# A change to a kernel

A Trainium2 kernel in raw Bass. Each change is traced through the code before it is run; then its result is given, and at the end why.

## The inputs

From the reference program:

~~~python
kernel_name = 'mk_vit_tower_cls_d4_tok_img256_r4_ffa447'
~~~

The reference program's inputs, by name, type and shape:

~~~text
x: float32 [2, 64, 128, 64]
cls_tok: float32 [1, 1, 64]
L0_tok_W: float32 [64, 1152]
L0_attn_x_mix: float32 [6, 64]
L0_attn_W_r: float32 [64, 64]
L0_attn_W_k: float32 [64, 64]
L0_attn_W_v: float32 [64, 64]
L0_attn_W_o: float32 [64, 64]
L0_attn_A_w: float32 [64, 64]
L0_attn_B_w: float32 [64, 64]
L0_attn_b_w: float32 [64]
L0_attn_A_a: float32 [64, 64]
L0_attn_B_a: float32 [64, 64]
L0_attn_b_a: float32 [64]
L0_attn_A_g: float32 [64, 128]
L0_attn_B_g: float32 [128, 64]
L0_attn_k_k: float32 [64]
L0_attn_k_a: float32 [64]
L0_attn_r_k: float32 [64]
L0_attn_gn_w: float32 [64]
L0_attn_gn_b: float32 [64]
L0_ffn_attention_mask: float32 [8, 1, 1, 1024]
L0_ffn_wr: float32 [64, 1]
L0_ffn_br: float32 [1]
L0_ffn_w1: float32 [64, 256]
L0_ffn_b1: float32 [256]
L0_ffn_w2: float32 [256, 64]
L0_ffn_b2: float32 [64]
L1_attn_Wq: float32 [64, 64]
L1_attn_bq: float32 [64]
L1_attn_Wk: float32 [64, 64]
L1_attn_bk: float32 [64]
L1_attn_Wv: float32 [64, 64]
L1_attn_bv: float32 [64]
L1_ffn_ln1_w: float32 [64]
L1_ffn_ln2_w: float32 [64]
L1_ffn_wq: float32 [64, 64]
L1_ffn_wk: float32 [32, 64]
L1_ffn_wv: float32 [32, 64]
L1_ffn_wo: float32 [64, 64]
L1_ffn_router_w: float32 [8, 64]
L1_ffn_w1: float32 [8, 170, 64]
L1_ffn_w2: float32 [8, 64, 170]
L1_ffn_w3: float32 [8, 170, 64]
L2_attn_w_qkv: float32 [192, 64]
L2_attn_w_proj: float32 [64, 64]
L2_attn_qn_w: float32 [2]
L2_attn_kn_w: float32 [2]
L2_ffn_router_w: float32 [32, 64]
L2_ffn_router_b: float32 [32]
L2_ffn_W1: float32 [32, 64, 16]
L2_ffn_b1: float32 [32, 16]
L2_ffn_W2: float32 [32, 16, 64]
L2_ffn_b2: float32 [32, 64]
L3_attn_wq: float32 [512, 65]
L3_attn_wv: float32 [512, 65]
L3_attn_wk: float32 [8, 64]
L3_attn_fanout_w: float32 [64, 65]
L3_attn_a2a: int32 [255]
L3_ffn_gate_w: float32 [64, 8]
L3_ffn_gate_b: float32 [8]
L3_ffn_w1: float32 [8, 64, 256]
L3_ffn_b1: float32 [8, 256]
L3_ffn_w2: float32 [8, 256, 64]
L3_ffn_b2: float32 [8, 64]
~~~

## The kernel

This version passes the check below. Parts that the changes do not touch are left out, as marked.

~~~python
from contextlib import ExitStack
import numpy as np
import concourse.bass as bass
from concourse import mybir
ALU = mybir.AluOpType
ACT = mybir.ActivationFunctionType
F32 = mybir.dt.float32
I32 = mybir.dt.int32
BF16 = mybir.dt.bfloat16
AX = mybir.AxisListType
B = 2
D = 64
SEQ = 1025
P = 114
NT = 9
T = B * NT
PADSEQ = P * NT
COLS = B * PADSEQ
# ... lines 19 to 24 stand in the diff
PATTERN = ("DAPDADADDPDADADA", "DAPDADAPDADADPDA", "DAPDADADDPDADADA", "DAPDADAPDADADPDA")
class Chain:
    def __init__(self, eng, sem):
        self.eng, self.sem, self.n = eng, sem, 0
    def __call__(self, ins):
        self.n += 1
        ins.then_inc(self.sem, 1)
        self.eng.wait_ge(self.sem, self.n)
def constants():
    c = {}
    ident = np.eye(128, dtype=np.float32)
# ... lines 36 to 38 left out
    for slot in range(18):
# ... lines 40 to 73 left out
    c["c_rope"] = np.ascontiguousarray(rope.reshape(NT, P, 2, 16).transpose(1, 2, 0, 3)).astype(np.float32)
    c["c_negmask"] = np.where(t > s, np.float32(-1e30), np.float32(0))
    e = np.arange(8)
    c["c_before8"] = np.tile((e[None, :] < e[:, None]).astype(np.float32).reshape(1, 8, 8), (P, 1, 1))
    c["c_causal"] = (t >= s).astype(np.float32)
    c["c_keep"] = np.triu(np.ones((128, 128), np.float32))
# ... lines 80 to 85 stand in the diff
    c["c_half"] = np.stack([half == 0, half == 1], 1).astype(np.float32)
    win = np.zeros((128, 2, 47), np.float32)
    for i in range(2):
        win[:64, i, 15] = 1.0 + i
# ... lines 90 to 92 left out
    own = ((np.arange(128)[:, None] // 64) == half[None, :])
# ... lines 94 to 100 left out
def bc(ap, n):
    return ap.unsqueeze(1).to_broadcast([ap.shape[0], n, ap.shape[1]])
def bcl(ap, w):
    return ap.unsqueeze(2).to_broadcast([ap.shape[0], ap.shape[1], w])
class Core:
    def __init__(self, nc, A, ctx):
        self.nc, self.A, self.ctx = nc, A, ctx
        self.ps = ctx.enter_context(nc.psum_tensor("ps", [128, 8, 512], F32))
        self.h = self.sb("h", [P, T, D])
        self.ident = self.sb("ident", [128, 128])
        self.written = nc.alloc_semaphore(name="out_written")
        self.sems = []
    def sb(self, name, shape, dt=F32, ctx=None):
        return (ctx or self.ctx).enter_context(self.nc.sbuf_tensor(name, shape, dt))
    def sem(self, name):
        self.sems.append(self.nc.alloc_semaphore(name=name))
        return self.sems[-1]
# ... lines 118 to 120 left out
            def _(pool):
                self.nc.clear_and_free_semaphores(self.sems)
        self.sems = []
def row(ap, n):
    return ap.unsqueeze(0).to_broadcast([n, ap.shape[0]])
def transposes(nc, K, src, rows, cols, done, free=None):
# ... lines 127 to 135 left out
        ins = nc.tensor.transpose(K.ps[:, u // 3, (u % 3) * P:(u % 3 + 1) * P],
                                  x[:, 2 * u:2 * u + 2, :].rearrange("p a b -> p (a b)"), K.ident[0:P, 0:P])
        if u % 3 == 2:
            ins.then_inc(done, 1)
def layernorm_dve(nc, dve, link, x, out, tmp, st, var_ready, std_ready, eps=1e-5):
# ... lines 141 to 150 left out
def root_act(nc, act, st, var_ready, std_ready, n=1):
    act.wait_ge(var_ready, n)
    nc.scalar.activation(st[:, 2, :], st[:, 1, :], ACT.Sqrt).then_inc(std_ready, 1)
def stage_embed(nc, K, A):
    with ExitStack() as ctx:
        sb = lambda n, s: K.sb("em_" + n, s, ctx=ctx)
        sem = lambda n: K.sem("em_" + n)
# ... lines 158 to 162 left out
        XT = sb("XT", [128, COLS])
# ... lines 164 to 166 left out
        emb_ps, emb_sb, tr_ps, edge_ok = sem("emb_ps"), sem("emb_sb"), sem("tr_ps"), sem("edge_ok")
        h_ok = sem("h_ok")
        ps = K.ps
        x = A["x"]
        with nc.Block() as block:
            @block.sync
            def _(sp):
                W = A["L0_tok_W"].rearrange("(a g) (s c) -> g s a c", g=4, c=64)
# ... lines 175 to 213 left out
            def _(pe):
# ... lines 215 to 220 left out
                def turn(g):
                    for j in range(3):
                        t = 3 * g + j
                        ins = nc.tensor.matmul(ps[0:P, g % 3, j * 64:(j + 1) * 64], XT[:, t * P:(t + 1) * P], id2[:],
                                               start=True, stop=True)
                    ins.then_inc(tr_ps, 1)
                pe.wait_ge(wc_sb, 2)
                for b in range(2):
                    pe.wait_ge(x_in[b], 32)
                    pe.wait_ge(pad_ok, b + 1)
                    for l in range(16):
                        for half in range(2):
                            rows = slice(64 * half, 64 * half + 64)
# ... lines 234 to 248 left out
def stage_rwkv(nc, K, A):
    outer = ExitStack()
    with outer:
        sb = lambda n, s: K.sb("rw_" + n, s, ctx=outer)
        TM = sb("TM", [P, T, 384])
        pre = dict(rows=sb("rows", [P, 5, 64]), rel=sb("rel", [P, 2, P]), sums=sb("sums", [P, 2]),
                   mask4=sb("mask4", [P, 4, P]), half=sb("half", [P, 8, 64]),
                   scaled_in=K.sem("rw_scaled_in"), chunks_in=K.sem("rw_chunks_in"))
# ... lines 257 to 270 left out
        sb = lambda n, s: K.sb("rp_" + n, s, ctx=ctx)
        sem = lambda n: K.sem("rp_" + n)
        ps, ident = K.ps, K.ident
        x2 = sb("x2", [P, T, 128])
        tmp = sb("tmp", [P, T, 64])
        st = sb("st", [P, 4, T])
        S = sb("S", [128, 2, PADSEQ + 1])
# ... lines 278 to 284 left out
        chain, var_ready, std_ready, x_ready, x_twice = (sem("chain"), sem("var"), sem("std"), sem("x"), sem("x_twice"))
        tr_ps, s_top, s_bot = sem("tr_ps"), sem("s_top"), sem("s_bottom")
# ... lines 287 to 310 left out
            def _(pool):
                nc.gpsimd.memset(BB[:], 0.0).then_inc(z_ok, 1)
                pool.wait_ge(z_ok, 1)
                nc.gpsimd.memset(S[64:128, :, 0:1], 0.0).then_inc(z_ok, 1)
                pool.wait_ge(z_ok, 2)
                pool.wait_ge(x_ready, 1)
                nc.gpsimd.tensor_copy(x2[:, :, 64:128], x2[:, :, 0:64]).then_inc(x_twice, 1)
# ... lines 318 to 390 left out
        sb = lambda n, s: K.sb("rs_" + n, s, ctx=ctx)
        sem = lambda n: K.sem("rs_" + n)
        ps, ident = K.ps, K.ident
        rows, rel, sums, c_in = pre["rows"], pre["rel"], pre["sums"], pre["scaled_in"]
        Bt, Kt = BK[:, :, 0], BK[:, :, 1]
        kk = sb("kk", [P, T, 64])
        tmp = sb("tmp", [P, T, 64])
# ... lines 398 to 405 left out
        st = sb("st", [P, 4, T])
        lm = sb("lm", [128, NT, 2])
        chain, achain = sem("chain"), sem("achain")
        w_bias, a_bias, gated, nsq, nroot, cum_ps = (sem("w_bias"), sem("a_bias"), sem("gated"), sem("nsq"),
                                                     sem("nroot"), sem("cum_ps"))
        e_ok, scaled, tr_ps, tr_sb, lm_ps = sem("exps"), sem("scaled"), sem("tr_ps"), sem("tr_sb"), sem("lm_ps")
# ... lines 412 to 447 left out
            def _(pool):
                pool.wait_ge(c_in, 112)
                nc.gpsimd.tensor_tensor(TM[:, :, A_], TM[:, :, A_], bc(rows[:, 1], T), ALU.add).then_inc(a_bias, 1)
                pool.wait_ge(scaled, 1)
                nc.gpsimd.tensor_copy(KK2[:, :, 1], KK).then_inc(kk_twice, 1)
# ... lines 453 to 498 left out
        sb = lambda n, s: K.sb("rc_" + n, s, ctx=ctx)
        ps, ident = K.ps, K.ident
        sem = lambda n: K.sem("rc_" + n)
# ... lines 502 to 614 left out
                def _(act):
                    for n in range(N):
                        act.wait_ge(t1_ps, n + 1)
                        if n >= GRPS:
                            act.wait_ge(dx_ps, n - GRPS + 1)
                        h = slice(0, P) if n < LAST else HIGH
                        nc.scalar.copy(flat(T1[h, n % GRPS]), ps[h, n % 4, 0:128]).then_inc(t1_sb, 1)
# ... lines 622 to 764 left out
        sb = lambda n, s: K.sb("ro_" + n, s, ctx=ctx)
        sem = lambda n: K.sem("ro_" + n)
        ps = K.ps
        tmp = sb("tmp", [P, T, 64])
        on = sb("on", [P, T, 64])
        st = sb("st", [P, 4, T])
# ... lines 771 to 774 left out
        c_in, chain, var_ready, std_ready = sem("c_in"), sem("chain"), sem("var"), sem("std")
        o_ok, tr_ps, tr_sb, y_ps = sem("o_ok"), sem("tr_ps"), sem("tr_sb"), sem("y_ps")
        with nc.Block() as block:
            @block.sync
            def _(sp):
                sp.dma_start(gn[:, 0, :], row(A["L0_attn_gn_w"], P)).then_inc(c_in, 16)
                sp.dma_start(gn[:, 1, :], row(A["L0_attn_gn_b"], P)).then_inc(c_in, 16)
                sp.wait_ge(z_ok, 1)
                for k in range(2):
                    sp.dma_start(Wo2[64 * k:64 * k + 64, 64 * k:64 * k + 64], A["L0_attn_W_o"]).then_inc(c_in, 16)
            @block.gpsimd
            def _(pool):
                nc.gpsimd.memset(Wo2[:], 0.0).then_inc(z_ok, 1)
# ... lines 788 to 803 left out
            def _(act):
                root_act(nc, act, st[:], var_ready, std_ready)
                for q in range(3):
                    act.wait_ge(tr_ps, q + 1)
                    nc.scalar.copy(OT[:, q], ps[:, q, 0:GRP]).then_inc(tr_sb, 1)
# ... lines 809 to 819 left out
def stage_depths(nc, K, A):
# ... lines 821 to 823 left out
    PAIRS = T // 2
    with ExitStack() as ctx:
        sb = lambda n, s: K.sb("md_" + n, s, ctx=ctx)
        sem = lambda n: K.sem("md_" + n)
        ps = K.ps
        xn, tmp, st = sb("xn", [P, T, 64]), sb("tmp", [P, T, 64]), sb("st", [P, 4, T])
        wr = sb("wr", [P, 64])
        br = sb("br", [P, 1])
        before = sb("before", [P, P])
        w1, w2 = sb("w1", [128, 256]), sb("w2", [128, 2, 64])
        b1, b2 = sb("b1", [128, 2]), sb("b2", [128, 1])
# ... lines 835 to 840 left out
        XT = sb("XT", [128, PAIRS * P])
        HT = sb("HT", [128, 2, 2, PAIRS * P])
        YT = sb("YT", [128, PAIRS * P])
        c_in, chain, var_ready, std_ready = sem("c_in"), sem("chain"), sem("var"), sem("std")
        x_ok, w_ok, tr_ps, tr_sb, row_ps, row_sb = (sem("x_ok"), sem("w_ok"), sem("tr_ps"), sem("tr_sb"),
                                                    sem("row_ps"), sem("row_sb"))
# ... lines 847 to 989 left out
    H = 8
    with ExitStack() as ctx:
        sb = lambda n, s: K.sb("la_" + n, s, ctx=ctx)
        sem = lambda n: K.sem("la_" + n)
        ps = K.ps
        xn, tmp, st = sb("xn", [P, T, 64]), sb("tmp", [P, T, 64]), sb("st", [P, 4, T])
        Win = sb("Win", [64, 3, 64])
        WT = sb("WT", [65, 192])
        XT = sb("XT", [65, COLS])
        XE = sb("XE", [65, B, 128])
# ... lines 1000 to 1017 left out
        c_in, chain, var_ready, std_ready = sem("c_in"), sem("chain"), sem("var"), sem("std")
        x_ok, wt_ps, wt_sb, tr_ps, tr_sb = sem("x_ok"), sem("wt_ps"), sem("wt_sb"), sem("tr_ps"), sem("tr_sb")
# ... lines 1020 to 1025 left out
        qd_ok, qe_ok, q_ok, stored, loaded = sem("qd_ok"), sem("qe_ok"), sem("q_ok"), sem("stored"), sem("loaded")
# ... lines 1027 to 1241 left out
def rms_dve(nc, dve, link, x, out, tmp, st, wrow, var_ready, std_ready, eps=1e-6):
# ... lines 1243 to 1249 left out
def stage_gqa(nc, K, A):
    with ExitStack() as ctx:
        x2 = K.sb("gq_x", [P, T, 64], ctx=ctx)
        W = ExpertWeights(K, ctx)
        gqa_attention(nc, K, A, x2, W)
        moe_top2(nc, K, A, x2, W)
class ExpertWeights:
    NE, FF = 8, 170
    HID = NE * FF
    NCH = -(-HID // 128)
    def __init__(self, K, ctx):
        self.rows = [min(128, self.HID - 128 * c) for c in range(self.NCH)]
        HID, NCH = self.HID, self.NCH
        self.wp = K.sb("ew_wp", [128, 3, 2, HID], BF16, ctx=ctx)
        self.w2T = K.sb("ew_w2T", [128, NCH, 64], ctx=ctx)
        self.rT = K.sb("ew_rT", [64, 8], ctx=ctx)
        self.in_, self.turned, self.copied, self.split = (K.sem("ew_in"), K.sem("ew_turned"), K.sem("ew_copied"),
                                                          K.sem("ew_split"))
    def inputs(self, K, ctx):
        HID, NCH = self.HID, self.NCH
# ... lines 1270 to 1295 left out
        sb = lambda n, s, dt=F32: K.sb("ga_" + n, s, dt, ctx=ctx)
        sem = lambda n: K.sem("ga_" + n)
        ps = K.ps
        xh, tmp, st, st2 = sb("xh", [P, T, 64]), sb("tmp", [P, T, 64]), sb("st", [P, 4, T]), sb("st2", [P, 4, T])
# ... lines 1300 to 1303 left out
        XT = sb("XT", [128, 3, GRP])
# ... lines 1305 to 1310 left out
        c_in, chain, var_ready, std_ready = sem("c_in"), sem("chain"), sem("var"), sem("std")
        x_ok, wt_ps, wt_sb, tr_ps, tr_sb = sem("x_ok"), sem("wt_ps"), sem("wt_sb"), sem("tr_ps"), sem("tr_sb")
# ... lines 1313 to 1438 left out
def gqa_maxima(nc, K, A, Q6, QT, KT, W):
    NH = 4
    with ExitStack() as ctx:
        sb = lambda n, s, dt=F32: K.sb("gm_" + n, s, dt, ctx=ctx)
        sem = lambda n: K.sem("gm_" + n)
        ps = K.ps
# ... lines 1445 to 1450 left out
        c_in, z_ok, chain, s_ps, max_ok, aug_ok, t_ps, t_act, t_dve = (
            sem("c_in"), sem("zeros"), sem("chain"), sem("s_ps"), sem("max_ok"), sem("aug_ok"), sem("t_ps"),
            sem("t_act"), sem("t_dve"))
# ... lines 1454 to 1466 left out
            def _(sp):
                sp.dma_start(neg[:], A["c_negmask"]).then_inc(c_in, 16)
# ... lines 1469 to 1591 left out
        sb = lambda n, s, dt=F32: K.sb("gt_" + n, s, dt, ctx=ctx)
# ... lines 1593 to 1604 left out
            def _(pool):
                for n, (b, c, j, hp) in enumerate(units):
                    if j >= 3 * c:
                        pool.wait_ge(exp_ok, n + 1)
                        d = PT[:, n % 4, :, 0:P]
                        nc.gpsimd.affine_select(out=d, in_=d, compare_op=ALU.is_ge, fill=0.0, base=0,
                                                pattern=[[0, 2], [1, P]], channel_multiplier=-1).then_inc(mask_ok, 1)
# ... lines 1612 to 1732 left out
            def _(sp):
                sp.dma_start(lnw[:], row(A["L1_ffn_ln2_w"], P)).then_inc(c_in, 16)
                sp.dma_start(before8[:], A["c_before8"]).then_inc(c_in, 16)
                sp.dma_start(exf[:], A["c_expand"]).then_inc(c_in, 16)
            @block.gpsimd
            def _(pool):
                link = Chain(pool, pch)
                link(nc.gpsimd.memset(lp[:], 0.0))
                pool.wait_ge(c_in, 48)
                link(nc.gpsimd.tensor_copy(ex[:], exf[:]))
# ... lines 1743 to 1787 left out
                def back(g):
                    dve.wait_ge(bk_ps, g + 1)
                    hh = K.h[:, 3 * g:3 * g + 3].rearrange("p a b -> p (a b)")
                    tt(hh, ps[0:P, 7, 0:192], hh, ALU.add).then_inc(bk_ok, 1)
# ... lines 1792 to 1818 left out
                def out(g):
                    act.wait_ge(dn_ps, (g + 1) * NCH)
                    if g >= 2:
                        act.wait_ge(bk_ps, g - 1)
                    nc.scalar.copy(OT[:, g % 2], ps[:, 6, 0:GRP]).then_inc(dn_sb, 1)
# ... lines 1824 to 1928 left out
            def _(sp):
                sp.dma_start(W3[:], A["L2_attn_w_qkv"].rearrange("(a o) d -> o a d", a=3)).then_inc(c_in, 16)
                sp.dma_start(wp[:], A["L2_attn_w_proj"]).then_inc(c_in, 16)
                sp.dma_start(qkw[:, 0], row(A["L2_attn_qn_w"], 128)).then_inc(c_in, 16)
                sp.dma_start(qkw[:, 1], row(A["L2_attn_kn_w"], 128)).then_inc(c_in, 16)
            @block.gpsimd
            def _(pool):
                nc.gpsimd.memset(zero[:], 0.0).then_inc(zero_ok, 1)
                nc.gpsimd.memset(V1[:], 1.0).then_inc(ones_ok, 1)
# ... lines 1938 to 2099 left out
            def _(sp):
                sp.dma_start(keep[:], A["c_keep"]).then_inc(c_in, 16)
# ... lines 2102 to 2283 left out
            def _(act):
                for g in range(4):
                    act.wait_ge(yt_ps, g + 1)
                    nc.scalar.copy(YT[:, g // 2, 512 * (g % 2):512 * (g % 2) + 512], ps[0:64, g, :]).then_inc(yt_sb, 1)
            @block.vector
            def _(dve):
                nc.vector.memset(YT[:, :, SEQ:PADSEQ], 0.0).then_inc(last_sb, 1)
                dve.wait_ge(last_ps, 1)
                nc.vector.tensor_copy(YT[:, :, SEQ - 1], ps[0:64, 4, 0:2]).then_inc(last_sb, 1)
                for g in range(NG):
                    dve.wait_ge(o_ps, g + 1)
                    hh = K.h[:, 3 * g:3 * g + 3, :].rearrange("p a b -> p (a b)")
                    nc.vector.tensor_tensor(hh, ps[0:P, (5 + g) % 8, 0:192], hh, ALU.add)
def routed(nc, K, A, pre, E, FF, names, capacity):
    BIG = 1e30
    HID = E * FF
    NCH = HID // 128
    rw, rb, w1n, b1n, w2n, b2n = names
    XR = 96
    RING = 8
    with ExitStack() as ctx:
# ... lines 2305 to 2328 left out
        if capacity:
# ... lines 2330 to 2332 left out
            yy, mk, cst = sb("yy", [P, 2, 192]), sb("mk", [P, 2, 192], mybir.dt.uint32), sb("cst", [P, 3, 192])
            e_ok, le_ok, oh_ok, cum_ps = sem("e_ok"), sem("le_ok"), sem("oh_ok"), sem("cum_ps")
        N = NG * NCH
        n_in = 9 if not capacity else 11
        with nc.Block() as block:
# ... lines 2338 to 2357 left out
            def _(pool):
                nc.gpsimd.memset(xo[:, :, 64:XR], 0.0).then_inc(z_ok, 1)
                pool.wait_ge(z_ok, 1)
                nc.gpsimd.memset(W1[64:XR], 0.0).then_inc(z_ok, 1)
                pool.wait_ge(z_ok, 2)
                nc.gpsimd.memset(b2[64:XR], 0.0).then_inc(z_ok, 1)
            @block.vector
            def _(dve):
# ... lines 2366 to 2411 left out
                def back(g):
                    dve.wait_ge(bk_ps, g + 1)
                    s = slice(3 * g, 3 * g + 3)
                    hh = K.h[:, s].rearrange("p a b -> p (a b)")
# ... lines 2416 to 2423 left out
                    FMAX = 3.4028234663852886e38
# ... lines 2425 to 2458 left out
                def out(g):
                    act.wait_ge(dn_ps, (g + 1) * NCH)
                    act.wait_ge(bk_ok, g) if g else None
                    nc.scalar.copy(OT[:, g % 2], ps[:, 4 + g % 2, 0:GRP]).then_inc(dn_sb, 1)
# ... lines 2463 to 2473 left out
            def _(pe):
# ... lines 2475 to 2477 left out
                if not capacity:
                    nc.tensor.transpose(ps[0:64, 6, 0:E], rin[:], K.ident[0:E, 0:E]).then_inc(rw_ps, 1)
                    pe.wait_ge(rw_sb, 1)
                pe.wait_ge(tr_sb, NG)
# ... lines 2482 to 2485 left out
                ins.then_inc(lg_ps, 1)
                pe.wait_ge(one_ok, 1)
                pe.wait_ge(z_ok, 3)
                transposes(nc, K, lambda t: xo[:, t, :], P, XR, xo_ps)
                if capacity:
                    pe.wait_ge(oh_ok, 2)
                    k2 = key[:].rearrange("p t e -> p (t e)")
                    nc.tensor.matmul(ps[0:P, 6, 0:T * E], tri[:], k2, start=True, stop=True)
                    nc.tensor.matmul(ps[0:P, 7, 0:T * E], onesP[:], k2, start=True, stop=True).then_inc(cum_ps, 1)
                pe.wait_ge(w1_ok, 1)
                pe.wait_ge(xo_sb, NG)
                def down(n):
                    g, c = n // NCH, n % NCH
                    pe.wait_ge(re_dve if n % 2 else re_act, n // 2 + 1)
                    if c == 0 and g >= 2:
                        pe.wait_ge(dn_sb, g - 1)
# ... lines 2502 to 2504 left out
                    nc.tensor.matmul(o, W2[:, c], H[:, n % RING], start=(c == 1), stop=(c >= NCH - 2)).then_inc(dn_ps, 1)
                def turn(g):
                    pe.wait_ge(dn_sb, g + 1)
# ... lines 2508 to 2513 left out
                for n in range(N + 2):
                    if n < N:
                        g, c = n // NCH, n % NCH
                        if n >= 4:
                            pe.wait_ge(re_dve if n % 2 else re_act, (n - 4) // 2 + 1)
                        nc.tensor.matmul(ps[:, n % 4, 0:GRP], W1[:, c * 128:(c + 1) * 128],
                                         XT[:, g * GRP:(g + 1) * GRP], start=True, stop=True).then_inc(up_ps, 1)
                    if n % 2 and n >= 3:
                        down(n - 3)
                        down(n - 2)
                        if (n - 2) % NCH == NCH - 1 and (n - 2) // NCH:
                            turn((n - 2) // NCH - 1)
# ... lines 2526 to 2537 stand in the diff
        SelT = sb("SelT", [128, 2, PADSEQ])
        fT = sb("fT", [65, 64])
        acc = sb("acc", [128, B, 2, 64])
        with ExitStack() as inner:
            si = lambda n, s, dt=F32: K.sb("di_" + n, s, dt, ctx=inner)
            QH = si("QH", [128, 8, SELP])
            KH, NK = si("KH", [128, 8, SELP]), si("NK", [128, 8, SELP])
            VR = si("VR", [128, B, 4, 8, 65])
# ... lines 2546 to 2552 stand in the diff
        sem = lambda n: K.sem("dp_" + n)
        ps = K.ps
        tmp, st = sb("tmp", [P, T, 64]), sb("st", [P, 4, T])
        ai, ci = sb("ai", [P, NSEL], I32), sb("ci", [128, 2], I32)
# ... lines 2557 to 2569 left out
        c_in, z_ok, chain, var_ready, std_ready = sem("c_in"), sem("zeros"), sem("chain"), sem("var"), sem("std")
        x_ok, sel_ok, w_ps, w_sb, g_ps, g_sb, xd_ok = (sem("x_ok"), sem("sel_ok"), sem("w_ps"), sem("w_sb"),
                                                       sem("g_ps"), sem("g_sb"), sem("xd_ok"))
        q_ps, q_sb, v_ps, v_sb, ks_ps = sem("q_ps"), sem("q_sb"), sem("v_ps"), sem("v_sb"), sem("ks_ps")
        with nc.Block() as block:
            @block.sync
            def _(sp):
                sp.dma_start(ai[:], row(A["L3_attn_a2a"], P)).then_inc(c_in, 16)
                sp.dma_start(ci[:, 0:1], A["L3_attn_a2a"][0:128].unsqueeze(1)).then_inc(c_in, 16)
                sp.dma_start(ci[0:127, 1:2], A["L3_attn_a2a"][128:NSEL].unsqueeze(1)).then_inc(c_in, 16)
                sp.dma_start(tok[:], A["c_token"]).then_inc(c_in, 16)
                sp.dma_start(tokrow[:], row(A["c_tokenrow"], 128)).then_inc(c_in, 16)
# ... lines 2582 to 2592 left out
            def _(pool):
                nc.gpsimd.memset(XG1[64:65], 1.0).then_inc(z_ok, 1)
                pool.wait_ge(z_ok, 1)
                nc.gpsimd.memset(XG1[64:65, :, NSEL:SELP], 0.0).then_inc(z_ok, 1)
            @block.vector
            def _(dve):
# ... lines 2599 to 2601 left out
                nc.vector.tensor_copy(xn[:, :, 64:128], xn[:, :, 0:64]).then_inc(x_ok, 1)
# ... lines 2603 to 2686 left out
def distance_attend(nc, K, A, QH, KH, NK, VR, KS, acc):
# ... lines 2688 to 2695 left out
    with ExitStack() as ctx:
# ... lines 2697 to 2704 left out
        c_in, qa_ok, red_ps, exp_ok, av_ps, av_sb, chain = (
# ... lines 2706 to 2708 left out
        with nc.Block() as block:
            @block.sync
            def _(sp):
                sp.dma_start(win[:], A["c_window"]).then_inc(c_in, 16)
                sp.dma_start(own[:], A["c_own"]).then_inc(c_in, 16)
# ... lines 2714 to 2746 left out
            def _(act):
                def exps(e):
# ... lines 2749 to 2751 left out
                    nc.scalar.activation(PP[:, e % 8], ps[:, e % 4, 0:SELP], ACT.Exp, scale=-0.125,
                                         bias=KS[:, e // 16, e % 4, e // 4 % 4:e // 4 % 4 + 1]).then_inc(exp_ok, 1)
                for n, (u, k, m) in enumerate(groups):
# ... lines 2755 to 2757 left out
                    if by[n] == "A":
                        if n >= RING:
                            act.wait_ge(red_ps, n - RING + 1)
                        for q in range(keys(k, m)):
                            s = 64 * k + 16 * q + m
                            ins = nc.scalar.activation(AD[:, n % RING, q], QA[:, u % 2], ACT.Abs,
                                                       bias=NK[:, u, s:s + 1])
# ... lines 2765 to 2780 left out
            def _(pe):
# ... lines 2782 to 2793 left out
                for n, (u, k, m) in enumerate(groups):
                    e = 4 * u + k
                    if m == 0:
                        if e >= 4:
                            pe.wait_ge(exp_ok, e - 3)
                        nc.tensor.matmul(ps[:, e % 4, 0:SELP], own[:, k], QH[:, u], start=True, stop=False,
                                         skip_group_check=True)
# ... lines 2801 to 2807 left out
                    for q in range(keys(k, m)):
                        last = m == (14 if (k, q) == (3, 3) else 15)
                        ins = nc.tensor.matmul(ps[32 * q:32 * q + 32, e % 4, 0:SELP], w, AD[:, n % RING, q],
                                               start=False, stop=last, skip_group_check=True)
                    ins.then_inc(red_ps, 1)
# ... lines 2813 to 2819 stand in the diff
        ps = K.ps
        sig, y = sb("sig", [P, T, 64]), sb("y", [P, T, 64])
        YT = sb("YT", [65, COLS])
        s_ps, sig_ok, y_ok, tr_ps, tr_sb, o_ps, one_ok = (sem("s_ps"), sem("sig_ok"), sem("y_ok"), sem("tr_ps"),
                                                          sem("tr_sb"), sem("o_ps"), sem("one_ok"))
        x_ok = sem("x_ok")
        flat = lambda a, g: a[:, 3 * g:3 * g + 3].rearrange("p a b -> p (a b)")
        with nc.Block() as block:
# ... lines 2828 to 2833 stand in the diff
                    for t in range(3 * g, 3 * g + 3):
                        i = (t % NT) * P
                        for k in range(2):
                            ins = nc.tensor.matmul(ps[0:P, g, (t % 3) * 64:(t % 3) * 64 + 64], SelT[:, k, i:i + P],
                                                   acc[:, t // NT, k], start=(k == 0), stop=(k == 1))
                    ins.then_inc(s_ps, 1)
                pe.wait_ge(y_ok, NG)
                transposes(nc, K, lambda t: y[:, t], P, 64, tr_ps)
                pe.wait_ge(one_ok, 1)
                for g in range(NG):
                    pe.wait_ge(tr_sb, g + 1)
# ... lines 2845 to 2850 left out
            def _(act):
                for g in range(NG):
                    act.wait_ge(s_ps, g + 1)
                    nc.scalar.activation(flat(sig, g), ps[0:P, g, 0:192], ACT.Sigmoid, scale=1.702).then_inc(sig_ok, 1)
                for g in range(NG):
                    act.wait_ge(tr_ps, g + 1)
                    nc.scalar.copy(YT[0:64, g * GRP:(g + 1) * GRP], ps[0:64, g, 0:GRP]).then_inc(tr_sb, 1)
            @block.vector
            def _(dve):
                nc.vector.tensor_tensor(K.h[:], K.h[:], xn[:, :, 0:64], ALU.add).then_inc(x_ok, 1)
                for g in range(NG):
                    dve.wait_ge(sig_ok, g + 1)
                    nc.vector.tensor_tensor(flat(y, g), ps[0:P, g, 0:192], flat(sig, g), ALU.mult).then_inc(y_ok, 1)
                dve.wait_ge(x_ok, 1)
# ... lines 2865 to 2872 stand in the diff
        for stage in stages:
            stage(nc, K, A)
            if stage in (stage_linear, stage_pairs):
                K.recycle_semaphores()
        written = K.written
        with nc.Block() as block:
            @block.sync
            def _(sp):
                for b in range(B):
                    sp.dma_start(out[b, 0:8 * P, :].rearrange("(t p) d -> p t d", p=P),
                                 K.h[:, b * NT:b * NT + 8, :]).then_inc(written, 16)
                    sp.dma_start(out[b, 8 * P:SEQ, :], K.h[0:P - 1, b * NT + 8, :]).then_inc(written, 16)
                sp.wait_ge(written, 64)
# ... lines 2886 to 2900 left out
~~~

## The check

Each version is built for the chip and then run in the instruction-level simulator with its race detector on. The run must end, and the outputs must be finite and agree with the reference within bounds. A version can fail by a data race, a semaphore race, a deadlock, NaN or inf, wrong values, a read of memory that it has not written, or a refusal by the build. The simulator fills memory that was never written with NaN and refuses most reads of bytes that still belong to an earlier tile. The race detector takes semaphore waits and drains, with what follows from them, as order. Queue order serves between TensorE's matmuls and transposes, except in the row-tile case below; on another engine it does not order a compute instruction's write after an earlier compute instruction's read, whatever the distance. It also counts as data races, when nothing orders them, two engines on one PSUM bank and 32-partition quadrant, reads included; two matmuls from different row tiles of one tiling mode into one bank and quadrant; and two Pool instructions in which different Q7 cores both read or both write the same 16 partitions, the cores being counted from each operand's start partition. A wait on an engine's compute instruction covers its earlier compute instructions. Most reads of SBUF or PSUM bytes last written under another tensor's name are refused, padding included.

## Change 1, to the kernel above

~~~diff
--- before.py
+++ after.py
@@ -19,6 +19,7 @@
 GRP = 3 * P
 NG = T // 3
 LAST = P - 2
+SLOTS = 336
 DECAY = -0.6065306597126334
 MID = 56
 LEVELS = (2, 4, 8, 16, 32)
@@ -80,6 +81,9 @@
     for n in (8, 32):
         c[f"c_eye{n}"] = np.eye(n, dtype=np.float32)
         c[f"c_first{n}"] = np.tile(np.arange(n, 0, -1, dtype=np.float32)[None, :], (P, 1))
+    slot = np.arange(8, dtype=np.float32) * SLOTS - 1
+    c["c_slot"] = np.tile(slot[None, :], (P, 1)).astype(np.float32)
+    c["c_dump"] = (8 * SLOTS + np.arange(T, dtype=np.float32)[None, :] * P + np.arange(P)[:, None]).astype(np.float32)
     c["c_token"] = np.ascontiguousarray(np.arange(PADSEQ, dtype=np.float32).reshape(NT, P).T)
     c["c_tokenrow"] = np.arange(PADSEQ, dtype=np.float32)
     half = (np.arange(128) // 16) % 2
@@ -2526,12 +2530,371 @@
                 turn(NG - 1)
 def stage_switch(nc, K, A):
     routed(nc, K, A, "sw_", 32, 16, ["L2_ffn_" + n for n in ("router_w", "router_b", "W1", "b1", "W2", "b2")], None)
-def stage_capacity(nc, K, A):
-    slots = -(-5 * B * SEQ // (4 * 8))
-    routed(nc, K, A, "cp_", 8, 256, ["L3_ffn_" + n for n in ("gate_w", "gate_b", "w1", "b1", "w2", "b2")], slots)
+class CapacityInputs:
+    E, FF, HALF, PARTS_ = 8, 256, 4, 3
+    def __init__(self, nc, K, ctx):
+        sb = lambda n, s, dt=F32: K.sb("ci_" + n, s, dt, ctx=ctx)
+        E, HALF = self.E, self.HALF
+        self.ROWS = E * SLOTS + T * P
+        self.xbuf = nc.dram_tensor("cp_xbuf", [self.ROWS, 64], F32, kind="Internal").ap()
+        self.ybuf = nc.dram_tensor("cp_ybuf", [self.ROWS, 64], F32, kind="Internal").ap()
+        self.gate, self.rbias, self.first = sb("gate", [128, E]), sb("rbias", [P, E]), sb("first", [P, E])
+        self.tri, self.onesP, self.rmask = sb("tri", [P, P]), sb("onesP", [P, P]), sb("rmask", [P, 1])
+        self.slot, self.dump = sb("slot", [P, E]), sb("dump", [P, T])
+        self.W1, self.W2 = sb("W1", [128, HALF, self.FF]), sb("W2", [128, 2 * E, 64])
+        self.b1in, self.b2in = sb("b1in", [2 * E, 128]), sb("b2in", [HALF, 128])
+        self.zero = sb("zero", [128, 24 * 64])
+        self.cst = sb("cst", [P, 3, 192])
+        self.small_in, self.weights_in, self.zero_ok, self.zeroed = (K.sem("ci_small"), K.sem("ci_weights"),
+                                                                     K.sem("ci_zero"), K.sem("ci_zeroed"))
+        self.filled = K.sem("ci_filled")
+    def load(self, sp, A):
+        E, HALF, ROWS = self.E, self.HALF, self.ROWS
+        for h in range(2):
+            sp.dma_start(self.gate[64 * h:64 * h + 64], A["L3_ffn_gate_w"]).then_inc(self.small_in, 16)
+        sp.dma_start(self.rbias[:], row(A["L3_ffn_gate_b"], P)).then_inc(self.small_in, 16)
+        sp.dma_start(self.first[:], A["c_first8"]).then_inc(self.small_in, 16)
+        sp.dma_start(self.tri[:], A["c_causal"]).then_inc(self.small_in, 16)
+        sp.dma_start(self.rmask[:], A["c_rowmask"]).then_inc(self.small_in, 16)
+        sp.dma_start(self.slot[:], A["c_slot"]).then_inc(self.small_in, 16)
+        sp.dma_start(self.dump[:], A["c_dump"]).then_inc(self.small_in, 16)
+        sp.dma_start(self.b1in[:], A["L3_ffn_b1"].rearrange("e (j p) -> (e j) p", j=2)).then_inc(self.small_in, 16)
+        for h in range(2):
+            sp.dma_start(self.b2in[:, 64 * h:64 * h + 64], A["L3_ffn_b2"][HALF * h:HALF * h + HALF]
+                         ).then_inc(self.small_in, 16)
+        sp.wait_ge(self.zero_ok, 1)
+        sp.dma_start(self.xbuf[0:E * SLOTS].rearrange("(p k) d -> p (k d)", p=128),
+                     self.zero[:, 0:E * SLOTS // 128 * 64]).then_inc(self.zeroed, 16)
+        sp.dma_start(self.ybuf[E * SLOTS:ROWS].rearrange("(p k) d -> p (k d)", p=P),
+                     self.zero[0:P, 0:T * 64]).then_inc(self.zeroed, 16)
+        for h in range(2):
+            sp.dma_start(self.W1[64 * h:64 * h + 64], A["L3_ffn_w1"][HALF * h:HALF * h + HALF].rearrange(
+                "e d f -> d e f")).then_inc(self.weights_in, 16)
+        sp.dma_start(self.W2[:], A["L3_ffn_w2"].rearrange("e f d -> (e f) d").rearrange("(c p) d -> p c d", p=128)
+                     ).then_inc(self.weights_in, 16)
+    def fill(self, nc, pool):
+        nc.gpsimd.memset(self.zero[:], 0.0).then_inc(self.zero_ok, 1)
+        pool.wait_ge(self.zero_ok, 1)
+        nc.gpsimd.memset(self.onesP[:], 1.0).then_inc(self.filled, 1)
+        for k, v in enumerate((1e4, -1e4, 0.0)):
+            pool.wait_ge(self.filled, k + 1)
+            nc.gpsimd.memset(self.cst[:, k], v).then_inc(self.filled, 1)
+def stage_capacity(nc, K, A, C):
+    E, HALF, PARTS_, ROWS = C.E, C.HALF, C.PARTS_, C.ROWS
+    CAP = -(-5 * B * SEQ // (4 * 8))
+    TILE = SLOTS // PARTS_
+    SIX = 6
+    TURNS = [slice(3 * g, 3 * g + 3) for g in range(5)] + [slice(15, 17), slice(17, 18)]
+    with ExitStack() as ctx:
+        sb = lambda n, s, dt=F32: K.sb("cp_" + n, s, dt, ctx=ctx)
+        sem = lambda n: K.sem("cp_" + n)
+        ps = K.ps
+        xo, tmp, st = sb("xo", [P, T, 64]), sb("tmp", [P, T, 64]), sb("st", [P, 4, T])
+        bT = sb("bT", [128, 2 * E + HALF])
+        XT = sb("XT", [128, T // 2 * P])
+        lg, key, pos, run = sb("lg", [P, T, E]), sb("key", [P, T, E]), sb("pos", [P, T, E]), sb("run", [P, T, E])
+        s1 = sb("s1", [P, 8, T])
+        idx = sb("idx", [P, T], mybir.dt.uint32)
+        XS = sb("XS", [TILE, HALF, PARTS_, 2, 64])
+        XE = sb("XE", [128, HALF, SLOTS])
+        H = sb("H", [128, 2 * HALF, 2, SLOTS])
+        OE = sb("OE", [128, HALF, SLOTS])
+        YS = sb("YS", [TILE, HALF, PARTS_, 2, 64])
+        YG = sb("YG", [P, T, 64])
+        mk = sb("mk", [P, 2, 192], mybir.dt.uint32)
+        chain, var_ready, std_ready, x_ok = sem("chain"), sem("var"), sem("std"), sem("x_ok")
+        b_ps, b_sb, tr_ps, tr_sb, lg_ps, e_ok, le_ok, key_ok, cum_ps = (
+            sem("b_ps"), sem("b_sb"), sem("tr_ps"), sem("tr_sb"), sem("lg_ps"), sem("e_ok"), sem("le_ok"),
+            sem("key_ok"), sem("cum_ps"))
+        idx_ok, sent, xe_ps, xe_act, xe_dve = sem("idx_ok"), sem("sent"), sem("xe_ps"), sem("xe_act"), sem("xe_dve")
+        slots_in = [sem(f"slots{e}") for e in range(HALF)]
+        back_in = [sem(f"back{k}") for k in range(len(TURNS))]
+        up_ps, re_act, re_dve, dn_ps, dn_sb, ys_ps, ys_sb, stored = (
+            sem("up_ps"), sem("re_act"), sem("re_dve"), sem("dn_ps"), sem("dn_sb"), sem("ys_ps"), sem("ys_sb"),
+            sem("stored"))
+        rows = lambda buf, h, e: buf[(HALF * h + e) * SLOTS:(HALF * h + e + 1) * SLOTS].rearrange("(i p) d -> p i d",
+                                                                                               p=TILE)
+        with nc.Block() as block:
+            @block.sync
+            def _(sp):
+                sp.wait_ge(sent, 16 * T)
+                for e in range(HALF):
+                    for h in range(2):
+                        sp.dma_start(XS[:, e, :, h, :], rows(C.xbuf, h, e)).then_inc(slots_in[e], 16)
+                for e in range(HALF):
+                    sp.wait_ge(ys_sb, e + 1)
+                    for h in range(2):
+                        sp.dma_start(rows(C.ybuf, h, e), YS[:, e, :, h, :]).then_inc(stored, 16)
+            @block.gpsimd
+            def _(pool):
+                pool.wait_ge(C.zeroed, 32)
+                for t in range(T):
+                    pool.wait_ge(idx_ok, t // SIX + 1)
+                    nc.gpsimd.indirect_dma_start(C.xbuf[:, :], bass.IndirectOffsetOnAxis(ap=idx[:, t:t + 1], axis=0),
+                                                 xo[:, t, :], None, bounds_check=ROWS - 1, oob_is_err=False
+                                                 ).then_inc(sent, 16)
+                pool.wait_ge(stored, 16 * 2 * HALF)
+                for k, turn in enumerate(TURNS):
+                    for t in range(turn.start, turn.stop):
+                        nc.gpsimd.indirect_dma_start(YG[:, t, :], None, C.ybuf[:, :],
+                                                     bass.IndirectOffsetOnAxis(ap=idx[:, t:t + 1], axis=0),
+                                                     bounds_check=ROWS - 1, oob_is_err=False).then_inc(back_in[k], 16)
+            @block.vector
+            def _(dve):
+                link = Chain(dve, chain)
+                tt = nc.vector.tensor_tensor
+                def norm(g):
+                    s = slice(SIX * g, SIX * g + SIX)
+                    x, o, w = K.h[:, s], xo[:, s], tmp[:, s]
+                    link(nc.vector.tensor_reduce(st[:, 0, s], x, AX.X, ALU.add))
+                    link(nc.vector.tensor_scalar(st[:, 0, s], st[:, 0, s], 1.0 / 64, None, ALU.mult))
+                    link(tt(o, x, bcl(st[:, 0, s], 64), ALU.subtract))
+                    link(tt(w, o, o, ALU.mult))
+                    link(nc.vector.tensor_reduce(st[:, 1, s], w, AX.X, ALU.add))
+                    nc.vector.tensor_scalar(st[:, 1, s], st[:, 1, s], 1.0 / 64, 1e-5, ALU.mult, ALU.add
+                                            ).then_inc(var_ready, 1)
+                    dve.wait_ge(std_ready, g + 1)
+                    link(nc.vector.reciprocal(st[:, 3, s], st[:, 2, s]))
+                    tt(o, o, bcl(st[:, 3, s], 64), ALU.mult).then_inc(x_ok, 1)
+                def place(g):
+                    s = slice(SIX * g, SIX * g + SIX)
+                    u = slice(SIX // 2 * g, SIX // 2 * g + SIX // 2)
+                    logits = ps[0:P, 6:8, 0:T // 2 * E].rearrange("p i (u e) -> p i u e", e=E)[:, :, u]
+                    dve.wait_ge(lg_ps, g + 1)
+                    link(tt(lg[:, s].rearrange("p (u i) e -> p i u e", i=2), logits,
+                            C.rbias[:].unsqueeze(1).unsqueeze(1).to_broadcast([P, 2, SIX // 2, E]), ALU.add))
+                    link(nc.vector.tensor_reduce(s1[:, 0, s], lg[:, s], AX.X, ALU.max))
+                    link(tt(key[:, s], lg[:, s], bcl(s1[:, 0, s], E), ALU.is_equal))
+                    link(tt(key[:, s], key[:, s], bc(C.first[:], SIX), ALU.mult))
+                    link(nc.vector.tensor_reduce(s1[:, 1, s], key[:, s], AX.X, ALU.max))
+                    last = [t for t in range(s.start, s.stop) if t % NT == NT - 1]
+                    if not last:
+                        tt(key[:, s], key[:, s], bcl(s1[:, 1, s], E), ALU.is_equal).then_inc(key_ok, 1)
+                    else:
+                        link(tt(key[:, s], key[:, s], bcl(s1[:, 1, s], E), ALU.is_equal))
+                        nc.vector.tensor_scalar(key[:, last[0]], key[:, last[0]], C.rmask[:, 0:1], None, ALU.mult
+                                                ).then_inc(key_ok, 1)
+                    dve.wait_ge(key_ok, g + 1)
+                    link(nc.vector.tensor_reduce(s1[:, 5, s], key[:, s], AX.X, ALU.add))
+                    link(tt(pos[:, s], key[:, s], bc(C.slot[:], SIX), ALU.mult))
+                    link(nc.vector.tensor_reduce(s1[:, 4, s], pos[:, s], AX.X, ALU.add))
+                    link(tt(s1[:, 4, s], s1[:, 4, s], C.dump[:, s], ALU.subtract))
+                    dve.wait_ge(cum_ps, g + 1)
+                    for t in range(s.start, s.stop):
+                        if t == 0:
+                            link(nc.vector.memset(run[:, 0], 0.0))
+                        else:
+                            link(tt(run[:, t], ps[0:P, 5, E * (t - 1):E * t], run[:, t - 1], ALU.add))
+                    link(tt(pos[:, s], ps[0:P, 4, E * s.start:E * s.stop].rearrange("p (t e) -> p t e", e=E),
+                            run[:, s], ALU.add))
+                    link(tt(pos[:, s], pos[:, s], key[:, s], ALU.mult))
+                    link(nc.vector.tensor_reduce(s1[:, 2, s], pos[:, s], AX.X, ALU.add))
+                    link(nc.vector.scalar_tensor_tensor(s1[:, 3, s], s1[:, 2, s], float(CAP), s1[:, 5, s], ALU.is_le,
+                                                        ALU.mult))
+                    link(tt(s1[:, 4, s], s1[:, 4, s], s1[:, 2, s], ALU.add))
+                    link(tt(s1[:, 4, s], s1[:, 4, s], s1[:, 3, s], ALU.mult))
+                    link(tt(s1[:, 4, s], s1[:, 4, s], C.dump[:, s], ALU.add))
+                    nc.vector.tensor_copy(idx[:, s], s1[:, 4, s]).then_inc(idx_ok, 1)
+                dve.wait_ge(C.filled, 4)
+                norm(0)
+                dve.wait_ge(C.small_in, 16 * 11)
+                norm(1)
+                place(0)
+                norm(2)
+                place(1)
+                place(2)
+                tt(lg[:], lg[:], bcl(s1[:, 0], E), ALU.subtract).then_inc(e_ok, 1)
+                dve.wait_ge(le_ok, 1)
+                link(nc.vector.tensor_reduce(s1[:, 1], lg[:], AX.X, ALU.add))
+                link(nc.vector.reciprocal(s1[:, 1], s1[:, 1]))
+                link(tt(s1[:, 3], s1[:, 3], s1[:, 1], ALU.mult))
+                def slots(e):
+                    dve.wait_ge(xe_ps, e + 1)
+                    nc.vector.tensor_copy(XE[:, e], ps[:, e, 0:SLOTS]).then_inc(xe_dve, 1)
+                def relu(u):
+                    e, j = HALF + u // 2, u % 2
+                    dve.wait_ge(up_ps, u + 1)
+                    nc.vector.tensor_scalar(H[:, u, 1], ps[:, 5 + 2 * (u % 2), 0:SLOTS], bT[:, 2 * e + j:2 * e + j + 1],
+                                            0.0, ALU.add, ALU.max).then_inc(re_dve, 1)
+                def rows_out(e):
+                    dve.wait_ge(ys_ps, e + 1)
+                    nc.vector.tensor_copy(YS[:, e].rearrange("p i h d -> p (i h d)"), ps[0:TILE, e, 0:384]
+                                          ).then_inc(ys_sb, 1)
+                dve.wait_ge(b_sb, 1)
+                slots(1)
+                relu(0)
+                relu(1)
+                relu(2)
+                slots(3)
+                relu(3)
+                relu(4)
+                relu(5)
+                rows_out(0)
+                relu(6)
+                relu(7)
+                rows_out(1)
+                rows_out(2)
+                rows_out(3)
+                FMAX = 3.4028234663852886e38
+                for k, s in enumerate(TURNS):
+                    n = 64 * (s.stop - s.start)
+                    dve.wait_ge(back_in[k], 16 * (s.stop - s.start))
+                    hh = K.h[:, s].rearrange("p a b -> p (a b)")
+                    y = YG[:, s].rearrange("p a b -> p (a b)")
+                    m = mk[:, k % 2, 0:n]
+                    link(tt(YG[:, s], YG[:, s], bcl(s1[:, 3, s], 64), ALU.mult))
+                    for i, (op, v) in enumerate(((ALU.is_gt, FMAX), (ALU.is_lt, -FMAX), (ALU.not_equal, None))):
+                        if v is None:
+                            link(tt(m, y, y, op))
+                        else:
+                            link(nc.vector.tensor_scalar(m, y, v, None, op))
+                        link(nc.vector.copy_predicated(y, m, C.cst[:, i, 0:n]))
+                    link(tt(hh, y, hh, ALU.add))
+            @block.scalar
+            def _(act):
+                def root(g):
+                    s = slice(SIX * g, SIX * g + SIX)
+                    act.wait_ge(var_ready, g + 1)
+                    nc.scalar.activation(st[:, 2, s], st[:, 1, s], ACT.Sqrt).then_inc(std_ready, 1)
+                def turned(g):
+                    act.wait_ge(tr_ps, g + 1)
+                    nc.scalar.copy(XT[:, g * GRP:(g + 1) * GRP], ps[:, g, 0:GRP]).then_inc(tr_sb, 1)
+                def slots(e):
+                    act.wait_ge(xe_ps, e + 1)
+                    nc.scalar.copy(XE[:, e], ps[:, e, 0:SLOTS]).then_inc(xe_act, 1)
+                def relu(u):
+                    e, j = u // 2, u % 2
+                    act.wait_ge(up_ps, u + 1)
+                    nc.scalar.activation(H[:, u, 0], ps[:, 4 + 2 * (u % 2), 0:SLOTS], ACT.Relu,
+                                         bias=bT[:, 2 * e + j:2 * e + j + 1]).then_inc(re_act, 1)
+                def out(e):
+                    act.wait_ge(dn_ps, e + 1)
+                    nc.scalar.activation(OE[:, e], ps[:, e, 0:SLOTS], ACT.Identity,
+                                         bias=bT[:, 2 * E + e:2 * E + e + 1]).then_inc(dn_sb, 1)
+                act.wait_ge(b_ps, 1)
+                nc.scalar.copy(bT[:], ps[:, 3, 0:2 * E + HALF]).then_inc(b_sb, 1)
+                root(0)
+                turned(0)
+                root(1)
+                turned(1)
+                root(2)
+                turned(2)
+                act.wait_ge(e_ok, 1)
+                nc.scalar.activation(lg[:], lg[:], ACT.Exp).then_inc(le_ok, 1)
+                slots(0)
+                relu(0)
+                relu(1)
+                slots(2)
+                relu(2)
+                relu(3)
+                out(0)
+                relu(4)
+                relu(5)
+                out(1)
+                relu(6)
+                relu(7)
+                out(2)
+                out(3)
+            @block.tensor
+            def _(pe):
+                def turn(g):
+                    pe.wait_ge(x_ok, g + 1)
+                    for u in range(3 * g, 3 * g + 3):
+                        ins = nc.tensor.transpose(ps[:, g, (u % 3) * P:(u % 3 + 1) * P],
+                                                  xo[:, 2 * u:2 * u + 2, :].rearrange("p a b -> p (a b)"),
+                                                  K.ident[0:P, 0:P])
+                    ins.then_inc(tr_ps, 1)
+                def score(g):
+                    pe.wait_ge(tr_sb, g + 1)
+                    for t in range(SIX * g, SIX * g + SIX):
+                        r = slice(64 * (t % 2), 64 * (t % 2) + 64)
+                        ins = nc.tensor.matmul(ps[0:P, 6 + t % 2, t // 2 * E:(t // 2 + 1) * E],
+                                               XT[r, t // 2 * P:(t // 2 + 1) * P], C.gate[r], start=True, stop=True)
+                    ins.then_inc(lg_ps, 1)
+                def count(g):
+                    pe.wait_ge(key_ok, g + 1)
+                    c = slice(SIX * E * g, SIX * E * (g + 1))
+                    k2 = key[:, SIX * g:SIX * g + SIX].rearrange("p t e -> p (t e)")
+                    nc.tensor.matmul(ps[0:P, 4, c], C.tri[:], k2, start=True, stop=True)
+                    nc.tensor.matmul(ps[0:P, 5, c], C.onesP[:], k2, start=True, stop=True).then_inc(cum_ps, 1)
+                pe.wait_ge(C.small_in, 16 * 11)
+                pe.wait_ge(C.filled, 4)
+                nc.tensor.transpose(ps[:, 3, 0:2 * E], C.b1in[:], K.ident[0:2 * E, 0:2 * E])
+                nc.tensor.transpose(ps[:, 3, 2 * E:2 * E + HALF], C.b2in[:], K.ident[0:HALF, 0:HALF]).then_inc(b_ps, 1)
+                turn(0)
+                score(0)
+                turn(1)
+                score(1)
+                count(0)
+                turn(2)
+                score(2)
+                count(1)
+                count(2)
+                def slots(e):
+                    pe.wait_ge(slots_in[e], 32)
+                    for i in range(PARTS_):
+                        ins = nc.tensor.transpose(ps[:, e, i * TILE:(i + 1) * TILE],
+                                                  XS[:, e, i].rearrange("p h d -> p (h d)"), K.ident[0:TILE, 0:TILE])
+                    ins.then_inc(xe_ps, 1)
+                def up(u):
+                    e, j = u // 2, u % 2
+                    if j == 0:
+                        pe.wait_ge(xe_dve if e % 2 else xe_act, e // 2 + 1)
+                    if u >= 2:
+                        pe.wait_ge(re_act, u - 1)
+                        pe.wait_ge(re_dve, u - 1)
+                    for h in range(2):
+                        r = slice(64 * h, 64 * h + 64)
+                        ins = nc.tensor.matmul(ps[:, 4 + 2 * (u % 2) + h, 0:SLOTS], C.W1[r, e, j * 128:j * 128 + 128],
+                                               XE[r, e], start=True, stop=True)
+                    ins.then_inc(up_ps, 1)
+                def down(e):
+                    pe.wait_ge(re_act, 2 * e + 2)
+                    pe.wait_ge(re_dve, 2 * e + 2)
+                    for j in range(2):
+                        for h in range(2):
+                            ins = nc.tensor.matmul(ps[64 * h:64 * h + 64, e, 0:SLOTS],
+                                                   C.W2[:, 2 * (HALF * h + e) + j], H[:, 2 * e + j, h], start=j == 0,
+                                                   stop=j == 1, skip_group_check=True)
+                    ins.then_inc(dn_ps, 1)
+                def back(e):
+                    pe.wait_ge(dn_sb, e + 1)
+                    for i in range(PARTS_):
+                        ins = nc.tensor.transpose(ps[0:TILE, e, 128 * i:128 * i + 128],
+                                                  OE[:, e, i * TILE:(i + 1) * TILE], K.ident[:])
+                    ins.then_inc(ys_ps, 1)
+                pe.wait_ge(tr_sb, 3)
+                pe.wait_ge(b_sb, 1)
+                pe.wait_ge(idx_ok, 3)
+                pe.wait_ge(C.weights_in, 48)
+                slots(0)
+                slots(1)
+                up(0)
+                up(1)
+                slots(2)
+                up(2)
+                up(3)
+                down(0)
+                slots(3)
+                up(4)
+                up(5)
+                down(1)
+                back(0)
+                up(6)
+                up(7)
+                down(2)
+                back(1)
+                down(3)
+                back(2)
+                back(3)
 NSEL = 255
 SELP = 256
-def stage_distance(nc, K, A):
+def stage_last(nc, K, A):
+    with ExitStack() as ctx:
+        C = CapacityInputs(nc, K, ctx)
+        stage_distance(nc, K, A, C)
+        stage_capacity(nc, K, A, C)
+def stage_distance(nc, K, A, C):
     with ExitStack() as ctx:
         sb = lambda n, s, dt=F32: K.sb("ds_" + n, s, dt, ctx=ctx)
         xn = sb("xn", [P, T, 128])
@@ -2546,7 +2909,7 @@
             KS = si("KS", [128, B, 4, 4])
             distance_prepare(nc, K, A, xn, SelT, fT, QH, KH, NK, VR, KS)
             distance_attend(nc, K, A, QH, KH, NK, VR, KS, acc)
-        distance_output(nc, K, A, xn, SelT, fT, acc)
+        distance_output(nc, K, A, xn, SelT, fT, acc, C)
 def distance_prepare(nc, K, A, xn, SelT, fT, QH, KH, NK, VR, KS):
     with ExitStack() as ctx:
         sb = lambda n, s, dt=F32: K.sb("dp_" + n, s, dt, ctx=ctx)
@@ -2813,7 +3176,7 @@
                     if (k, m) == (0, 15) and u:
                         weigh(u - 1)
                 weigh(7)
-def distance_output(nc, K, A, xn, SelT, fT, acc):
+def distance_output(nc, K, A, xn, SelT, fT, acc, C):
     with ExitStack() as ctx:
         sb = lambda n, s, dt=F32: K.sb("dq_" + n, s, dt, ctx=ctx)
         sem = lambda n: K.sem("dq_" + n)
@@ -2828,6 +3191,11 @@
             @block.gpsimd
             def _(pool):
                 nc.gpsimd.memset(YT[64:65], 1.0).then_inc(one_ok, 1)
+                pool.wait_ge(one_ok, 1)
+                C.fill(nc, pool)
+            @block.sync
+            def _(sp):
+                C.load(sp, A)
             @block.tensor
             def _(pe):
                 for g in range(NG):
@@ -2865,8 +3233,7 @@
                 for g in range(NG):
                     dve.wait_ge(o_ps, g + 1)
                     nc.vector.tensor_tensor(flat(K.h, g), ps[0:P, g, 0:192], flat(K.h, g), ALU.add)
-STAGES = [stage_embed, stage_rwkv, stage_depths, stage_linear, stage_gqa, stage_pairs, stage_switch, stage_distance,
-          stage_capacity]
+STAGES = [stage_embed, stage_rwkv, stage_depths, stage_linear, stage_gqa, stage_pairs, stage_switch, stage_last]
 def program(nc, A, out, stages):
     with ExitStack() as ctx:
         K = Core(nc, A, ctx)
~~~

### Trace

1. The hunks in order.
   - Constants: `SLOTS = 336`, `c_slot` = 336e − 1, and `c_dump` = 2688 + 114t + p.
   - `CapacityInputs`: DRAM `xbuf` and `ybuf` [4740, 64], weights, small constants, and semaphores small, weights, zero, zeroed and filled.
   - New `stage_capacity`: SBUF tiles, 37 semaphores, and PSUM banks 0-2 (turn), 3 (biases), 4-5 (counts, then up), 6-7 (logits, then up), with 0-3 reused for slots, down and back.
   - `stage_last` wraps distance and capacity. `distance_output` gains `C.fill` on Pool and `C.load` on sync. `STAGES` is shortened.

2. Index arithmetic. CAP = ceil(10250/32) = 321, which is at most 336. A kept token in expert e at 1-based position q gets (336e − 1 − dump + q)·1 + dump = 336e + q − 1. A dropped or masked token gets its own dump row: `s1[:, 3]` is 0 through the CAP test or through `s1[:, 5]` = 0. The largest index is 2688 + 17·114 + 113 = 4739 = ROWS − 1. Rows never repeat inside one scatter, so the duplicate-index hazard is absent.

3. Are the DRAM bytes written before they are read? `xbuf[0:2688]` is zeroed as 128 × 21 rows, and `zero[:, 0:1344]` fits in 1536 columns. `ybuf[2688:4740]` is 114 × 18 rows. Pool waits `C.zeroed` at 32, which is the full sum of two DMAs, before any scatter. The sync queue waits `sent` at 288 = 16·18 before reading slots. The `ybuf` slot rows are all stored (4 × 2 DMAs of 336 rows), and `stored` at 128 comes before the gathers. Every row read has a writer.

4. Counts. `small_in`: gate 2, rbias, first, tri, rmask, slot, dump, b1in, b2in 2 = 11 DMAs, matching `16 * 11`. `weights_in`: W1 2 + W2 1 = 48. `filled`: onesP 1, then cst 2, 3, 4, matching the wait at 4. `back_in[5]` takes 2 × 16 and `back_in[6]` takes 16, matching the waits. `slots_in[e]` takes 32. No mismatch appears.

5. Lifetimes. The C tiles are allocated in the context of `stage_last`, outside both stages, so DMAs still in flight when the output block ends target live names. C adds about 18.8 KB. The rings in the distance stage are left out, so no total can be formed there. The capacity tiles add roughly 68 KB over C and the core tiles, far from the limit.

6. DVE `norm(0)`: reduce, scale, subtract, square and reduce are linked. `var_ready` goes to ACT `root(0)`, `std_ready` is waited, the reciprocal is linked, and the last multiply increments `x_ok`. The PE `turn(0)` waits `x_ok` 1 and writes bank 0. ACT `turned(0)` copies it to XT and raises `tr_sb` to 1. The bias transposes go to bank 3, ACT reads them after `b_ps`, and PE reuses bank 3 only after `b_sb`. These are ordered.

7. Row tiles in `score(g)`. Even t uses XT rows 0-63 into bank 6, and odd t uses rows 64-127 into bank 7 (`6 + t % 2`). Different row tiles therefore never share a bank here.

8. Who reads banks 6 and 7 meanwhile? `place(0)` does `dve.wait_ge(lg_ps, 1)` and then reads `ps[0:P, 6:8, ...]`, columns 0:24 of each bank. `score(1)` writes `ps[0:P, 6 + t % 2, 24:48]` in the same two banks and the same quadrants 0-3. The columns are disjoint, but the hazard is per bank and 32-partition quadrant: the Trainium skill's PSUM page says two engines on one bank and quadrant collide even at different columns. Is there an order between the two?

9. The waits on the PE side. The PE order is turn(0), score(0), turn(1), score(1), count(0). `turn(1)` waits `x_ok` 2, and `score(1)` waits `tr_sb` 2.
   - `tr_sb` 2 comes from ACT `turned(1)`, after `tr_ps` 2, after `x_ok` 2.
   - `x_ok` 2 is the last instruction of `norm(1)`.
   - The DVE order is norm(0), norm(1), place(0), so `x_ok` 2 fires before `place(0)` reads the logits.
   - ACT's `root(1)` depends on `norm(1)` as well, not on place(0).
   - The first PE wait that implies the logits read is `key_ok` 1 in `count(0)`, placed after `score(1)`.

   So `score(1)` does not follow the read.

10. Does the read follow `score(1)`, in the other direction? Of TensorE's increments, `place(0)` waits only `lg_ps` 1, raised by the last matmul of `score(0)`, and later `cum_ps` 1. The logits read precedes the `cum_ps` wait. Neither direction is ordered: the TensorE writes and the DVE read of banks 6 and 7 are concurrent. The likely timing puts the read early, but the detector takes only waits and drains as order.

11. The middle trip. PE runs `score(2)` after `count(0)`, with `tr_sb` 3 coming from `norm(2)`, which precedes `place(1)` on DVE. The logits read of `place(1)` waits `lg_ps` 2 only. The same pair is open again. On the last trip, `place(2)` reads after `lg_ps` 3 with no later score; PE reuses banks 6-7 in `up(1)` only after `idx_ok` 3. That one is closed.

12. Banks 4 and 5 by contrast. `count(1)` waits `key_ok` 2, which is raised in `place(1)` after all of `place(0)`'s PSUM reads, and `count(2)` waits `key_ok` 3. `up(0)` follows `idx_ok` 3. These close.

13. The expert loop. `up(u)` for u ≥ 2 waits both `re_act` and `re_dve` at u − 1, freeing the bank pair used at u − 2. Halves h = 0 and 1 go to separate banks. `down(0)` into bank 0 follows `xe_act` 1 through `up(0)`, and `down(1)` follows `xe_dve` 1 through `up(2)`. `down(3)` into bank 3 follows `xe_dve` 2 through `up(6)`. `back(e)` waits `dn_sb`, and `rows_out(e)` waits `ys_ps`. The order of calls on PE, ACT and DVE has no cycle: `rows_out(0)` needs `back(0)`, which needs `out(0)`, and ACT issues that before relu(4).

14. The scatters. The 18 scatters into `C.xbuf[:, :]` have no wait among themselves. Their actual rows are disjoint. How a checker bounds an indirect destination is not something the Trainium skill says, and if it took the whole buffer the result would again be a data race.

15. Weighing. Index math, counts and memory initialisation hold, and no cycle or illegal operand shows. The one certain fault is met in the first third of the new block: the `place(0)` logits read against the `score(1)` matmuls on banks 6 and 7, repeated at `place(1)` against `score(2)`. No semaphore path joins them on any schedule. The forecast is a reported PSUM bank conflict, a data race.

Verdict before the run: it fails with a data race (chance of passing: 10 in 100).

### Result

The version failed with a data race.

~~~text
PsumBankConflict: PSUM bank conflict (core 0): PE WRITE(ps) and the earlier DVE READ(ps) both use PSUM bank 6, partitions 0-31, and nothing orders them: the earlier instruction is DVE instruction #1725 and engine PE is only synchronized with DVE instructions through #1724.
Prior Instruction I-17061 : DVE TensorTensor wait:S[cp_lg_ps]>=1 out=[dt.float32@cp_lg_set:[[144, 114], [8, 2], [16, 3], [1, 8]]] in=[dt.float32@ps_set+3072:[[4096, 114], [512, 2], [1, 24]], dt.float32@ci_rbias_set:[[8, 114], [0, 2], [0, 3], [1, 8]]] op=AluOpType.add  update:S[cp_chain]++1
Current Instruction I-17450 :  PE Matmult wait:S[cp_tr_sb]>=2 out=[dt.float32@ps_set+3096:[[4096, 114], [1, 8]]] in=[dt.float32@ci_gate_set:[[8, 64], [1, 8]], dt.float32@cp_XT_set+342:[[1026, 64], [1, 114]]] start_tensor_calc=True stop_tensor_calc=True tile_size=(64, 128) tile_position=(0, 0) 
~~~

## Trying a fix

Steps 8 to 11 found this: DVE #1725 is the bank-6 logits read of `place(0)`, and the current matmul, waiting `cp_tr_sb` >= 2, belongs to `score(1)`. Calling each `count(g)` before `score(g + 1)` supplies the order through `key_ok`; the `score(2)` pair gets the same cure.

~~~diff
--- before.py
+++ after.py
@@ -2825,9 +2825,9 @@
                 score(0)
                 turn(1)
+                count(0)
                 score(1)
-                count(0)
                 turn(2)
+                count(1)
                 score(2)
-                count(1)
                 count(2)
                 def slots(e):
~~~

`key_ok` rises after the linked logits read, so each later `score` follows that read. No cycle appears: `place(0)` needs only `lg_ps` 1, `place(1)` only `lg_ps` 2, and `norm(2)` gets its root after `turn(1)`. No semaphore, count or space changes. The remaining risk is the 18 scatters into `C.xbuf` with no order among themselves, should the detector take the whole buffer as their destination. A pass is likelier than not. Chance of passing: 77 in 100.

The patched version passed the check.

The run confirms that `count(g)` before `score(g + 1)` is enough for this check, in the simulator and not on a chip. The patch cures both pairs. `score(1)` and `score(2)` now also wait out the key computation, an overlap given up where a semaphore on the logits read would do. The forecast's "needs only `lg_ps` 1" and "only `lg_ps` 2" are false: `place(g)` also waits `cum_ps`, which `count(g)` supplies.

## Why change 1 failed

The deciding rule, in the check and in the Trainium skill's PSUM page, goes by bank and 32-partition quadrant, so disjoint columns protect nothing. Before the change, the printed part of `routed` raises `lg_ps` once, after a wait for `tr_sb` at `NG`; its logits lines are left out, so it is likely that the whole set of matmuls came before the read.

A chip could be harmed: that page measures this pairing as `PSUM_COLLISION`, status 1004, with wrong data for colliding reads. It needs actual overlap in time.

The trace in hindsight. Steps 8 to 10 decided it, and they hold. The numbers recounted agree: 37 semaphores, 18,780 bytes for C and 67,328 bytes for the capacity tiles per partition, last index 4739, 11 small DMAs.

Step 11's second pair, `place(1)` against `score(2)`, follows from the same lines though the message does not name it; the patch orders both pairs at once, so no run tested the second alone. Step 14's doubt about the 18 scatters is settled for this check: the patched version keeps them without a wait among themselves and passes. Step 5 left the distance stage's SBUF total open because not all of its tiles are printed; the build of the patched version closes it.

To carry over. When a stage is split into groups that pipeline TensorE against VectorE or ScalarE, check for each group's PSUM access which wait orders it against the next group's matmul into the same bank and quadrant, in one direction or the other, even where the columns are disjoint.
